# A change to a kernel

A Trainium2 kernel in Tile. Each change is traced through the code before it is run; then its result is given, and at the end why.

## The inputs

From the reference program:

~~~python
kernel_name = 'mk_gnn_resnorm_d1_gnn_r8_b42399'
_drawn_inputs = setup_inputs
def setup_inputs(seed: int=0):
    np.random.seed(seed)
    _w = jnp.asarray
    def _rec_inputs():
        import jax
        import jax.numpy as jnp
        _gk = jax.random.key(seed)
        x = -0.000202 + 1 * jax.random.normal(jax.random.fold_in(_gk, 1), (12500, 128), jnp.float32)
        _s = jax.random.randint(jax.random.fold_in(_gk, 2), (200000,), 0, 12500, jnp.int32)
        _d = jax.random.randint(jax.random.fold_in(_gk, 3), (200000,), 0, 12500, jnp.int32)
        _loop = jnp.arange(12500, dtype=jnp.int32)
        src = jnp.concatenate([_s, _d, _loop])
        dst = jnp.concatenate([_d, _s, _loop])
        _o = jnp.argsort(dst, stable=True)
        src = src[_o]
        dst = dst[_o]
        return (x, src, dst)
    x, src, dst = _rec_inputs()
    def _L0_gnn_setup():
        import jax, jax.numpy as jnp
        import numpy as np
        N_NODES = 6250
        N_EDGES = 100000
        IN_FEAT = 128
        OUT_FEAT = 128
        key = jax.random.key(seed)
        ks = jax.random.split(key, 9)
        s = 1.0 / np.sqrt(IN_FEAT)
        return {'x': jax.random.normal(ks[0], (N_NODES, IN_FEAT), dtype=jnp.float32), 'src': jax.random.randint(ks[1], (N_EDGES,), 0, N_NODES), 'dst': jax.random.randint(ks[2], (N_EDGES,), 0, N_NODES), 'W1': jax.random.uniform(ks[3], (IN_FEAT, OUT_FEAT), jnp.float32, -s, s), 'b1': jax.random.uniform(ks[4], (OUT_FEAT,), jnp.float32, -s, s), 'W2': jax.random.uniform(ks[5], (OUT_FEAT, 1), jnp.float32, -s, s), 'b2': jax.random.uniform(ks[6], (1,), jnp.float32, -s, s), 'W4': jax.random.uniform(ks[7], (IN_FEAT, OUT_FEAT), jnp.float32, -s, s), 'b4': jax.random.uniform(ks[8], (OUT_FEAT,), jnp.float32, -s, s)}
    _L0_gnn_all = _L0_gnn_setup()
    _L0_gnn_in = {k: v for k, v in _L0_gnn_all.items() if k in ('W1', 'b1', 'W2', 'b2', 'W4', 'b4')}
    del _L0_gnn_all
    return {'x': x, 'src': src, 'dst': dst, 'L0_gnn_W1': _L0_gnn_in['W1'], 'L0_gnn_b1': _L0_gnn_in['b1'], 'L0_gnn_W2': _L0_gnn_in['W2'], 'L0_gnn_b2': _L0_gnn_in['b2'], 'L0_gnn_W4': _L0_gnn_in['W4'], 'L0_gnn_b4': _L0_gnn_in['b4']}
def setup_inputs(seed=0):
    import zlib
    import numpy as np
    out = dict(_drawn_inputs(seed))
    spreads = {}
    factors = {'L0_gnn_b1': 26.638}
    for name, (base, spread) in spreads.items():
        noise = np.random.default_rng([zlib.crc32(name.encode()), seed]).standard_normal(out[name].shape)
        drawn = base * np.exp(spread * noise) if base else spread * noise
        out[name] = jnp.asarray(drawn.astype(out[name].dtype))
    for name, factor in factors.items():
        out[name] = (out[name] * factor).astype(out[name].dtype)
    return out
~~~

## The kernel

This version passes the check below. Parts that the changes do not touch are left out, as marked.

~~~python
from contextlib import ExitStack, contextmanager
import concourse.bass as bass
import concourse.tile as tile
from concourse import mybir
from concourse.bass import IndirectOffsetOnAxis, ds
from concourse.masks import make_identity
from concourse._compat import with_exitstack
# ... lines 8 to 13 stand in the diff
SP = mybir.EngineType.SP
P = 128
D = 128
K = 8
BE = K * P
SUB = 2
WB = 96
SW = 41
AW = 130
G = 4
TC = 8
TG = 7
NZ = 10
AHEAD = 4
# ... lines 28 to 33 stand in the diff
    ctx: ExitStack,
    tc: tile.TileContext,
    x: bass.AP,
    src: bass.AP,
    dst: bass.AP,
    W1: bass.AP,
    b1: bass.AP,
    W2: bass.AP,
    b2: bass.AP,
    W4: bass.AP,
    b4: bass.AP,
    out: bass.AP,
):
# ... lines 47 to 58 stand in the diff
        t = max(1, (N - n0) // P)
        p_ = min(P, (N - n0) // t)
        chunks.append((n0, p_, t))
        n0 += p_ * t
# ... lines 63 to 100 stand in the diff
    for name, v in (("b1_r", b1), ("w2_r", W2), ("b4_r", b4)):
        rows[name] = const.tile([P, D], F32, name=name)
        nc.sync.dma_start(
            rows[name], bass.AP(tensor=v.tensor, offset=v.offset, ap=[[0, P], [1, D]]))
    b4_r, b1_r, w2_r = rows["b4_r"], rows["b1_r"], rows["w2_r"]
# ... lines 106 to 111 stand in the diff
                   allow_small_or_imprecise_dtypes=True)
    iota_p = const.tile([P, 1], F32, name="iota_p")
    nc.gpsimd.iota(iota_p, pattern=[[0, 1]], base=0, channel_multiplier=1,
                   allow_small_or_imprecise_dtypes=True)
    lag = const.tile([P, P], F32, name="lag")
    nc.gpsimd.iota(lag, pattern=[[-1, P]], base=0, channel_multiplier=1,
                   allow_small_or_imprecise_dtypes=True)
    wneg = const.tile([P, D], F32, name="wneg")
    eps_c = const.tile([P, 1], F32, name="eps_c")
    nc.vector.memset(eps_c, EPS)
    ones_r = const.tile([1, P], F32, name="ones_r")
    nc.vector.memset(ones_r, 1.0)
# ... lines 124 to 136 stand in the diff
            return c
        ge = [at_least(f"ge{i}", i * SW) for i in range(4)]
        eb = [at_least(f"eb{i}", 3 * SW + i) for i in range(1, 4)]
        m12 = const.tile([P, 1], F32, name="m12")
        nc.vector.tensor_sub(m12, ge[3], ge[1])
        m2 = const.tile([P, 1], F32, name="m2")
        nc.vector.tensor_sub(m2, ge[3], ge[2])
        one_c = const.tile([P, 1], F32, name="one_c")
        nc.vector.tensor_sub(one_c, ge[3], eb[2])
        place_c = const.tile([P, 1], F32, name="place_c")
        nc.vector.tensor_add(place_c, ge[1], ge[2])
        nc.vector.tensor_scalar(place_c, place_c, -float(SW), None, op0=OP.mult)
        nc.vector.tensor_add(place_c, place_c, iota_p)
        nc.vector.scalar_tensor_tensor(place_c, ge[3], -4.0 * N, place_c, op0=OP.mult, op1=OP.add)
        yb_buf = [const.tile([P, D], F32, name=f"yb{i}") for i in range(2)]
        bh = const.tile([P, D], BF16, name="bh")
        b1_s = const.tile([P, D], F32, name="b1_s")
        e_c = const.tile([P, 1], F32, name="e_c")
        nc.vector.memset(b1_s, 0.0)
        for i in range(3):
            nc.vector.tensor_copy(bh, b1_r)
            nc.vector.tensor_scalar(e_c, iota_p, float(WB + i), None, op0=OP.is_equal)
            nc.vector.scalar_tensor_tensor(b1_s, bh, e_c, b1_s, op0=OP.mult, op1=OP.add)
# ... lines 160 to 162 left out
        behind = const.tile([P, P], F32, name="behind")
        nc.vector.memset(behind, -4.0)
        for i in range(3):
            nc.vector.tensor_copy(behind[:WB, i * SW:(i + 1) * SW], lag[:WB, :SW])
        at = behind[WB:, 3 * SW:3 * SW + 3]
        nc.vector.tensor_scalar(at, lag[WB:, 3 * SW:3 * SW + 3], float(WB - 3 * SW), 4.25,
                                op0=OP.is_equal, op1=OP.mult)
        nc.vector.tensor_scalar(at, at, -4.0, None, op0=OP.add)
        return place_c, one_c, m12, m2, yb_buf, behind
    wx_buf = [const.tile([P, K, AW], F32, name=f"wx{i}") for i in range(3)]
    for t in wx_buf:
        nc.vector.memset(t[:, :, D + 1:], 1.0)
# ... lines 175 to 191 stand in the diff
    base_c = const.tile([P, NK, SUB], F32, name="base_c")
    base_cs = base_c.rearrange("p b h -> p (b h)")
# ... lines 194 to 200 stand in the diff
        nc.vector.tensor_scalar(base_b[:, b0:b1_], base_r[:, c0:c1:SUB], float(N - WB), None,
                                op0=OP.min)
        nc.vector.tensor_copy(base_f[:, c0:c1], base_r[:, c0:c1])
        pb = ps.tile([P, G, P], F32, name="pw").rearrange("p g d -> p (g d)")[:, :c1 - c0]
        nc.tensor.matmul(pb, ones_r, base_f[:, c0:c1], start=True, stop=True)
        first = first_c[:, c0:c1]
        nc.vector.tensor_copy(first, pb)
        for h in range(SUB):
            nc.vector.tensor_scalar(base_c[:, b0:b1_, h], first[:, ::SUB], float(N - WB), None,
                                    op0=OP.min)
        nc.vector.tensor_scalar(first, first, float(N - SW), None, op0=OP.min)
        nc.vector.tensor_sub(far[:, c0:c1], first, base_cs[:, c0:c1])
        nc.vector.memset(far[WB:, c0:c1], 0.25)
        lo = max(b0, 1)
        nc.vector.tensor_sub(step_c[:, lo:b1_], base_c[:, lo:b1_, 0], base_c[:, lo - 1:b1_ - 1, 0])
    def check_bases():
        nc.vector.tensor_copy(bad[:, 0:1], base_c[:, 0:1, 0])
        nc.vector.tensor_scalar(bad[:, 1:2], base_c[:, NK - 1:, 0], -1.0, float(N - WB),
                                op0=OP.mult, op1=OP.add)
        nc.vector.tensor_reduce(bad[:, 2:3], step_c, AX.X, OP.max)
        nc.vector.tensor_scalar(bad[:, 2:3], bad[:, 2:3], -float(WB), None, op0=OP.add)
        nc.vector.tensor_reduce(bad[:, 3:4], step_c, AX.X, OP.min)
        nc.vector.tensor_scalar(bad[:, 3:4], bad[:, 3:4], -1.0, None, op0=OP.mult)
    checked = [4]
    def check(t, width):
        c = checked[0]
        checked[0] += 2
        n = t.shape[0]
        nc.vector.tensor_reduce(bad[:n, c:c + 1], t, AX.XY, OP.max)
        nc.vector.tensor_reduce(bad[:n, c + 1:c + 2], t, AX.XY, OP.min)
        nc.vector.tensor_scalar(bad[:n, c:c + 1], bad[:n, c:c + 1], -float(width - 1), None,
# ... lines 232 to 289 stand in the diff
        name="ps_h", bufs=2, space=bass.MemoryType.PSUM
    ) as ps_h, tc.tile_pool(
        name="ps_l", bufs=1, space=bass.MemoryType.PSUM
    ) as ps_l:
        parts, blocks = {}, {}
# ... lines 295 to 298 left out
        def table_load(c):
# ... lines 300 to 302 left out
            xt = xt[:, h % 2 * BE:(h % 2 + 1) * BE].rearrange("p (t d) -> p t d", d=D)
# ... lines 304 to 306 left out
        def table_chunk(c, xt):
            n0, np_, m = chunks[c]
            zt = zbuf[NX + c % 3]
            py = ps_h.tile([P, K, D], F32, name="ph")
            for g0 in range(0, m, G):
                g = min(G, m - g0)
                px = ps_l.tile([P, G, P], F32, name="pd" if g0 else "pw")
                for j in range(g):
                    nc.tensor.transpose(px[:, j, :np_], xt[:np_, g0 + j, :], ident[:np_, :np_])
                xT = tp.tile([P, G, P], F32, name="txT")
                nc.scalar.activation(xT[:, :g, :np_], px[:, :g, :np_], AF.Copy)
                for j in range(g):
                    pe = nc.tensor.matmul(py[:np_, g0 + j, :], xT[:, j, :np_], wts[:, 0, :],
                                          start=True, stop=True)
            dve = nc.vector.tensor_copy(zt[:np_, :m, :D], py[:np_, :m, :])
            act = nc.scalar.activation(zt[:np_, :m, D:], xt[:np_, :m, :], AF.Copy)
# ... lines 323 to 326 left out
        def after(instructions):
            with ExitStack() as stack:
                for i in instructions:
                    stack.enter_context(tc.issue_after(i.ins))
                yield
        def load_block(b):
            base = nc.values_load(base_b[0:1, b:b + 1], engines=[SP], min_val=0, max_val=N - WB,
                                  skip_runtime_bounds_check_because="base_b is at most N - WB")
            xw = wp.tile([P, D], F32, name="xw", bufs=5)
            nc.sync.dma_start(xw[:WB], x[ds(base, WB), :])
            blocks[b] = {"base": base, "xw": xw}
        def window(b):
            d = blocks[b]
            pw = ps_l.tile([P, G, P], F32, name="pw")[:, 0, :]
            nc.tensor.transpose(pw[:, :WB], d["xw"][:WB], ident[:WB, :WB])
            xwT = wp.tile([P, P], F32, name="xwT", bufs=4)
            nc.scalar.activation(xwT[:, :WB], pw[:, :WB], AF.Copy)
            pw = ps_l.tile([P, G, P], F32, name="pw")[:, 0, :]
            nc.tensor.matmul(pw[:WB], xwT[:, :WB], wts[:, 0, :], start=True, stop=True)
            yb = yb_buf[b % 2]
            nc.scalar.activation(yb[:WB], pw[:WB], AF.Copy)
            ns = min(SUB, NS - b * SUB)
            py = ps_l.tile([P, G, P], F32, name="pw")[:, :ns, :]
            for h in range(ns):
                pick = wp.tile([P, P], F32, name="pick")
                nc.vector.tensor_scalar(pick[:YB], behind[:YB],
                                        far[:YB, b * SUB + h:b * SUB + h + 1], None,
                                        op0=OP.is_equal)
                nc.tensor.matmul(py[:, h, :], pick[:YB], yb[:YB], start=True, stop=True)
            yh = wp.tile([P, SUB, D], BF16, name="yh")
            nc.scalar.activation(yh[:, :ns, :], py, AF.Copy)
            nc.vector.scalar_tensor_tensor(py, yh[:, :ns, :], m12, py, op0=OP.mult, op1=OP.add)
            ym = wp.tile([P, SUB, D], BF16, name="ym")
            nc.scalar.activation(ym[:, :ns, :], py, AF.Copy)
            y3 = wp.tile([P, SUB, D], BF16, name="y3")
            nc.vector.scalar_tensor_tensor(y3[:, :ns, :], ym[:, :ns, :], m2, py,
                                           op0=OP.mult, op1=OP.add)
# ... lines 364 to 372 stand in the diff
            parts[s] = {"oh": oh}
        def spread_y(s):
            d = parts[s]
            b, h = divmod(s, SUB)
            d["ph"] = ps_h.tile([P, K, D], F32, name="ph")
            for k in range(tiles(s) if s >= NH else 0):
                nc.tensor.matmul(d["ph"][:, k, :], d["oh"][:, k, :], blocks[b]["y3"][:, h, :],
# ... lines 380 to 389 stand in the diff
            b, h = divmod(s, SUB)
            for k0 in range(0, K, G):
                px = ps_l.tile([P, G, P], F32, name="pw")
                for j in range(G):
                    nc.tensor.transpose(px[:, j, :], rows_of(s)[:, k0 + j, :], ident)
                xT = tp.tile([P, G, P], F32, name="txT")
                nc.scalar.activation(xT, px, AF.Copy)
                for j in range(G):
                    ph = d["ph"][:, k0 + j, :]
                    nc.tensor.matmul(ph, d["oh"][:, k0 + j, :], blocks[b]["y3"][:, h, :],
                                     start=True, stop=False)
                    nc.tensor.matmul(ph, xT[:, j, :], wneg, start=False, stop=True)
        def weights(s):
            n = tiles(s)
            d = parts[s]
            zs = rows_of(s)
            xs = zs if s < NH else zs[:, :, D:]
            wx = wx_buf[s % 3]
            h = wp.tile([P, K, D], F32, name="h")
# ... lines 409 to 422 stand in the diff
            for k in range(n):
                scaled = nc.scalar.activation(wx[:, k, :D], xs[:, k, :], AF.Copy,
                                              scale=wx[:, k, D:D + 1])
            return summed, scaled
        def add_up(s):
            n = tiles(s)
            d = parts.pop(s)
            b, h = divmod(s, SUB)
            bd = blocks[b]
            if h == 0:
                bd["pa"] = ps_l.tile([P, AW], F32, name="pa")
                if carry[0] is not None:
                    sh = wp.tile([P, P], F32, name="sh")
                    nc.vector.tensor_scalar(sh[:WB, :WB], lag[:WB, :WB], step_c[:WB, b:b + 1],
                                            None, op0=OP.is_equal)
                    nc.tensor.matmul(bd["pa"][:WB], sh[:WB, :WB], carry[0][:WB],
# ... lines 439 to 445 stand in the diff
                                 start=False, stop=True)
            for k in range(n):
                nc.tensor.matmul(bd["pa"][:WB], d["ow"][:, k, :], wx_buf[s % 3][:, k, :],
                                 start=h == 0 and k == 0 and carry[0] is None,
                                 stop=end and k == n - 1)
            if end:
                total(b)
        def total(b):
            d = blocks.pop(b)
# ... lines 455 to 472 stand in the diff
            nc.vector.bn_aggr(mv[:WB, i, :], st[:WB])
            of.append(d["base"])
            left = NK - 1 - b
            if len(of) == LB or (left < 12 and len(of) == 2 and left != 2) or left in (0, 1, 3):
                m = len(of)
                sd = wp.tile([P, LB], F32, name="sd")
                rooted[0] = nc.scalar.activation(
                    sd[:WB, :m], mv[:WB, :m, 1], AF.Sqrt, bias=eps_c[:WB])
                nc.vector.reciprocal(sd[:WB, :m], sd[:WB, :m])
                ready.extend((base, v[:WB, j, :], mv[:WB, j, 0:1], sd[:WB, j:j + 1])
                             for j, base in enumerate(of))
                batch.clear()
            for _ in range(min(1 if left >= 12 else 3, len(ready))):
                base, vb, mean, rstd = ready.pop(0)
                o = wp.tile([P, D], F32, name="o", bufs=4)
                nc.vector.tensor_scalar(o[:WB], vb, mean, rstd, op0=OP.subtract, op1=OP.mult)
                nc.sync.dma_start(out[ds(base, WB), :], o[:WB])
            assert left or not ready
        def fetch(b):
            if b < NK:
                load_block(b)
        xts, done = [], []
        def chunk():
# ... lines 496 to 511 stand in the diff
        while len(done) < len(chunks):
            chunk()
# ... lines 514 to 524 stand in the diff
            one_hot(0)
            spread_y(0)
# ... lines 527 to 537 stand in the diff
                fetch(s // SUB + 2)
                if s + SUB < NS:
                    window(s // SUB + 1)
            if s + 1 < NS:
                spread_y(s + 1)
            if s < NS - 1:
                one_hot_w(s)
            if s == NS - 2:
                one_hot_w(s + 1)
            if s < NS:
                weighted = weights(s)
            if s + 2 < NS:
                one_hot(s + 2)
            if s > 1:
                with after(weighted if s == NS else [rooted[0]] if s > NS else []):
                    add_up(s - 2)
    bad_i = const.tile([P, 1], I32, name="bad_i")
    with tc.tile_pool(name="post_ps", bufs=1, space=bass.MemoryType.PSUM) as pps:
        one = const.tile([P, 1], F32, name="one")
        nc.vector.tensor_reduce(one, bad, AX.X, OP.max)
        pb = pps.tile([P, P], F32, name="pb2")
        nc.tensor.transpose(pb, one.to_broadcast([P, P]), ident)
        nc.vector.tensor_reduce(one, pb, AX.X, OP.max)
# ... lines 561 to 572 stand in the diff
    groups = [(t, min(TG, NF - t), P) for t in range(0, NF, TG)]
    if N % P:
        groups.append((NF, 1, N % P))
    with tc.tile_pool(name="g_dram", bufs=1, space=bass.MemoryType.DRAM) as dram:
        z = dram.tile([NR, 2 * D], F32, name="z")
        acc = dram.tile([NR, AW], F32, name="acc")
        with tc.tile_pool(name="g_pre", bufs=1) as ep:
            ZW = 3 * AW
            zero = ep.tile([P, ZW], F32, name="zero")
            nc.vector.memset(zero, 0.0)
            acc_flat = acc.rearrange("(p r) c -> p (r c)", p=P)
            for c in range(0, NR // P * AW, ZW):
                c1 = min(c + ZW, NR // P * AW)
                nc.scalar.dma_start(acc_flat[:, c:c1], zero[:, :c1 - c])
            for r in range(N, NR, P):
                n = min(P, NR - r)
                nc.scalar.dma_start(z[r:r + n, :], zero[:n, :2 * D])
        with tc.tile_pool(name="g_tab", bufs=2) as tp, tc.tile_pool(
            name="g_tab_ps", bufs=2, space=bass.MemoryType.PSUM
        ) as tps:
            for t0, nt, n in groups:
# ... lines 594 to 600 left out
                for j in range(nt):
                    px = tps.tile([P, P], F32, name="gpx")
                    nc.tensor.transpose(px[:, :n], xs[:n, j, :], ident[:n, :n])
                    xT = tp.tile([P, P], F32, name="gxT")
                    nc.scalar.activation(xT[:, :n], px[:, :n], AF.Copy)
                    py = tps.tile([P, D], F32, name="gpy")
                    nc.tensor.matmul(py[:n], xT[:, :n], wneg, start=True, stop=True)
                    nc.scalar.activation(ny[:n, j, :], py[:n], AF.Copy)
                nc.sync.dma_start(rows[:, :, :D], ny[:n, :nt, :])
        with tc.tile_pool(name="gen1", bufs=1) as g1, tc.tile_pool(
            name="gen", bufs=2
        ) as gp, tc.tile_pool(name="gen_ps", bufs=2, space=bass.MemoryType.PSUM) as gps:
            lower = g1.tile([P, P], F32, name="lower")
            nc.vector.tensor_scalar(lower, iota_row, iota_p, None, op0=OP.is_lt)
            spare = g1.tile([P, 1], F32, name="spare")
            nc.vector.tensor_scalar(spare, iota_p, float(N), None, op0=OP.add)
            b1_r = g1.tile([P, D], F32, name="b1_r")
            w2_r = g1.tile([P, D], F32, name="w2_r")
# ... lines 619 to 633 stand in the diff
                        nc.gpsimd.indirect_dma_start(
                            out=t[:n], out_offset=None, in_=z,
                            in_offset=IndirectOffsetOnAxis(ap=i[:n, k:k + 1], axis=0))
                    h = gp.tile([P, D], F32, name="gh")
                    nc.vector.tensor_sub(h[:n], zs[:n, :D], zd[:n, :D])
                    nc.vector.tensor_add(h[:n], h[:n], b1_r[:n])
                    hs = gp.tile([P, D], F32, name="ghs")
                    lg = gp.tile([P, 1], F32, name="glg")
                    nc.vector.scalar_tensor_tensor(
                        hs[:n], h[:n], 0.0, w2_r[:n], op0=OP.max, op1=OP.mult, accum_out=lg[:n])
                    m = gp.tile([P, AW], F32, name="gm")
                    nc.scalar.activation(m[:n, D:D + 1], lg[:n], AF.Sigmoid, bias=b2_c[:n])
                    nc.vector.memset(m[:n, D + 1:], 1.0)
                    nc.vector.tensor_scalar(m[:n, :D], zs[:n, D:], m[:n, D:D + 1], None,
                                            op0=OP.mult)
                    pd = gps.tile([P, P], F32, name="gpd")
                    nc.tensor.transpose(pd[:, :n], df[:n, k:k + 1].to_broadcast([n, P]),
                                        ident[:n, :n])
                    same = gp.tile([P, P], F32, name="gsame")
                    nc.vector.tensor_scalar(same[:n, :n], pd[:n, :n], df[:n, k:k + 1], None,
                                            op0=OP.is_equal)
                    pm = gps.tile([P, AW], F32, name="gpm")
                    nc.tensor.matmul(pm[:n], same[:n, :n], m[:n], start=True, stop=True)
                    a = gp.tile([P, AW], F32, name="ga")
                    nc.scalar.activation(a[:n], pm[:n], AF.Copy)
                    e = gp.tile([P, P], F32, name="ge")
                    c = gp.tile([P, 4], F32, name="gc")
                    nc.vector.scalar_tensor_tensor(
                        e[:n, :n], same[:n, :n], 1.0, lower[:n, :n], op0=OP.mult, op1=OP.mult,
                        accum_out=c[:n, 0:1])
                    nc.vector.tensor_scalar(c[:n, 1:2], c[:n, 0:1], 0.0, None, op0=OP.is_gt)
                    nc.vector.tensor_sub(c[:n, 2:3], spare[:n], df[:n, k:k + 1])
                    nc.vector.tensor_mul(c[:n, 3:4], c[:n, 1:2], c[:n, 2:3])
                    to = gp.tile([P, 1], I32, name="gto")
                    nc.vector.tensor_add(to[:n], c[:n, 3:4], df[:n, k:k + 1])
# ... lines 669 to 678 stand in the diff
            for t0, nt, n in groups:
                for j in range(nt):
                    r0 = (t0 + j) * P
                    a = fp.tile([P, AW], F32, name="fa")
# ... lines 683 to 686 left out
                    nc.tensor.transpose(px[:, :n], xs[:n], ident[:n, :n])
                    xT = fp.tile([P, P], F32, name="fxT")
                    nc.scalar.activation(xT[:, :n], px[:, :n], AF.Copy)
                    py = fps.tile([P, D], F32, name="fpy")
                    nc.tensor.matmul(py[:n], xT[:, :n], wts[:, 1, :], start=True, stop=True)
                    u = fp.tile([P, D], F32, name="fu")
                    nc.vector.tensor_add(u[:n], py[:n], b4_r[:n])
                    sw = fp.tile([P, 1], F32, name="fsw")
                    nc.vector.tensor_scalar(sw[:n], a[:n, D:D + 1], 1.0, None, op0=OP.add)
                    v = fp.tile([P, D], F32, name="fv")
                    nc.vector.scalar_tensor_tensor(
                        v[:n], xs[:n], sw[:n], a[:n, :D], op0=OP.mult, op1=OP.subtract)
                    nc.vector.scalar_tensor_tensor(
                        v[:n], u[:n], a[:n, D + 1:], v[:n], op0=OP.mult, op1=OP.add)
# ... lines 701 to 705 left out
                    nc.scalar.activation(sd[:n], mv[:n, 1:2], AF.Sqrt, bias=eps_c[:n])
                    nc.vector.reciprocal(sd[:n], sd[:n])
                    o = fp.tile([P, D], F32, name="fo")
                    nc.vector.tensor_scalar(
                        o[:n], v[:n], mv[:n, 0:1], sd[:n], op0=OP.subtract, op1=OP.mult)
                    nc.scalar.dma_start(out[r0:r0 + n, :], o[:n])
_INS = ['x', 'src', 'dst', 'L0_gnn_W1', 'L0_gnn_b1', 'L0_gnn_W2', 'L0_gnn_b2', 'L0_gnn_W4', 'L0_gnn_b4']
def kernel(**inputs):
# ... lines 714 to 718 left out
    for name in _INS:
        a = _np.ascontiguousarray(inputs[name])
        arrays[f"in_{name}_dram"] = a
        args.append(nc.dram_tensor(f"in_{name}_dram", a.shape, mybir.dt.from_np(a.dtype), kind="ExternalInput").ap())
    shape = tuple(inputs['x'].shape)
# ... lines 724 to 728 left out
~~~

## The check

Each version is built for the chip and then run in the instruction-level simulator with its race detector on. The run must end, and the outputs must be finite and agree with the reference within bounds. A version can fail by a data race, a semaphore race, a deadlock, NaN or inf, wrong values, a read of memory that it has not written, or a refusal by the build. The simulator fills memory that was never written with NaN and refuses most reads of bytes that still belong to an earlier tile. Tile gives a tile its slot at its first write; tiles of one tag take their slots in the order in which the code first writes them, while other ready work may be reordered; a deadlock over slots is found when the kernel is built.

## Change 1, to the kernel above

~~~diff
--- before.py
+++ after.py
@@ -8,6 +8,7 @@
 F32 = mybir.dt.float32
 BF16 = mybir.dt.bfloat16
 I32 = mybir.dt.int32
+U16 = mybir.dt.uint16
 AF = mybir.ActivationFunctionType
 OP = mybir.AluOpType
 AX = mybir.AxisListType
@@ -28,6 +29,10 @@
 LB = 6
 NH = 8
 FIRST = P // K
+PLAIN = 2 * FIRST
+CE = 1050
+BIG = 1 << 16
+NOT = P
 EPS = 1e-5
 @with_exitstack
 def gnn_resnorm(
@@ -47,12 +52,13 @@
     nc = tc.nc
     N = x.shape[0]
     E = src.shape[0]
-    NB = E // BE
-    TAIL = E - NB * BE
-    NS = NB + (1 if TAIL else 0)
+    E1 = PLAIN * BE
+    NS = PLAIN - (E1 - E) // CE
+    NF = PLAIN + (E - E1) // CE
+    TAIL = E - E1 - (NF - PLAIN) * CE
     NK = -(-NS // SUB)
     KT = -(-TAIL // P)
-    RT = TAIL - (KT - 1) * P
+    assert NS == NF + 1 and TAIL <= BE and SUB == 2 and N < BIG
     chunks = [(n0, P, TC) for n0 in range(0, N - P * TC + 1, P * TC)]
     n0 = len(chunks) * P * TC
     while n0 < N:
@@ -63,38 +69,52 @@
     const = ctx.enter_context(tc.tile_pool(name="const", bufs=1))
     dram = ctx.enter_context(tc.tile_pool(name="dram", bufs=1, space=bass.MemoryType.DRAM))
     z = dram.tile([N, 2 * D], F32, name="z")
-    src_i = const.tile([P, K, NS], I32, name="src_i")
-    rel = const.tile([P, K, NS], F32, name="rel")
-    off = const.tile([P, K, NS], BF16, name="off")
-    sets = [(0, FIRST), (FIRST, P - FIRST)]
-    sets += [(s0, min(P, NS - s0)) for s0 in range(P, NS, P)]
-    ep = ctx.enter_context(tc.tile_pool(name="edges", bufs=2))
-    def load(eng, edges, s0, n):
-        t = ep.tile([P, BE], I32, name="e_i")
-        full = min(s0 + n, NB) - s0
+    ep = ctx.enter_context(tc.tile_pool(name="edges", bufs=1))
+    pp = ctx.enter_context(tc.tile_pool(name="placed", bufs=2))
+    sets = [(s0, min(P, NS - s0), min(P, NF - s0)) for s0 in range(PLAIN, NS, P)]
+    placed = {0: (const.tile([P, K, PLAIN], I32, name="src0"),
+                  const.tile([P, K, PLAIN], F32, name="rel0"),
+                  const.tile([P, K, PLAIN], BF16, name="off0"))}
+    def set_of(s):
+        s0 = 0 if s < PLAIN else PLAIN + (s - PLAIN) // P * P
+        return placed[s0], s - s0
+    def load_first(edges, s0):
+        t = const.tile([P, P], I32, name="f_i")
+        nc.sync.dma_start(
+            t, edges[s0 * BE:s0 * BE + P * P].rearrange("(p e) -> p e", e=P))
+        return t
+    def load(i):
+        s0, n, full = sets[i]
+        es = ep.tile([P, CE], I32, name="es")
+        ed = ep.tile([P, CE + 1], I32, name="ed")
+        e0 = E1 + (s0 - PLAIN) * CE
         if full < n:
-            nc.vector.memset(t[:n, :], 0)
-        eng.dma_start(
-            t[:full, :], edges[s0 * BE:(s0 + full) * BE].rearrange("(s e) -> s e", e=BE))
-        if full < n:
-            eng.dma_start(
-                t[full:n, :TAIL], edges[NB * BE:E].rearrange("(s e) -> s e", s=1))
-        return t
-    def load_first(edges):
-        t = const.tile([P, P], I32, name="f_i")
-        nc.sync.dma_start(t, edges[:P * P].rearrange("(p e) -> p e", e=P))
-        return t
-    src_f = load_first(src)
+            nc.vector.memset(es[:n, :], 0)
+            nc.vector.memset(ed[:n, :], N)
+        for t, edges, m in ((es, src, CE), (ed, dst, CE + 1)):
+            nc.sync.dma_start(t[:full, :m], bass.AP(
+                tensor=edges.tensor, offset=edges.offset + e0, ap=[[CE, full], [1, m]]))
+            if full < n:
+                nc.sync.dma_start(
+                    t[full:n, :TAIL], edges[E - TAIL:E].rearrange("(s e) -> s e", s=1))
+        bb = ep.tile([P, 1], I32, name="bb")
+        with nc.allow_non_contiguous_dma(reason="each block's first dst"):
+            nc.sync.dma_start(bb[:n], bass.AP(
+                tensor=dst.tensor, offset=dst.offset + e0, ap=[[SUB * CE, n // SUB], [0, SUB], [1, 1]]))
+        return es, ed, bb
+    src_f = load_first(src, 0)
     base_r = const.tile([1, NS], I32, name="base_r")
     def load_bases(c0, c1):
+        e0, step = (c0 * BE, BE) if c0 < PLAIN else (E1, CE)
         with nc.allow_non_contiguous_dma(reason="each part's first dst"):
             nc.sync.dma_start(base_r[:, c0:c1], bass.AP(
-                tensor=dst.tensor, offset=dst.offset + c0 * BE, ap=[[0, 1], [BE, c1 - c0]]))
+                tensor=dst.tensor, offset=dst.offset + e0, ap=[[0, 1], [step, c1 - c0]]))
     load_bases(0, FIRST)
     wts = const.tile([P, 2, D], F32, name="wts")
     nc.sync.dma_start(wts[:, 0, :], W1)
-    dst_f = load_first(dst)
-    load_bases(FIRST, NS)
+    dst_f = load_first(dst, 0)
+    load_bases(FIRST, PLAIN)
+    load_bases(PLAIN, NS)
     ident = const.tile([P, P], F32, name="ident")
     make_identity(nc, ident)
     rows = {}
@@ -106,6 +126,8 @@
     b2_c = const.tile([P, 1], F32, name="b2_c")
     nc.sync.dma_start(b2_c, bass.AP(tensor=b2.tensor, offset=b2.offset, ap=[[0, P], [1, 1]]))
     nc.sync.dma_start(wts[:, 1, :], W4)
+    src_g = load_first(src, FIRST)
+    dst_g = load_first(dst, FIRST)
     ident_b = const.tile([P, P], BF16, name="ident_b")
     iota_row = const.tile([P, P], F32, name="iota_row")
     nc.gpsimd.iota(iota_row, pattern=[[1, P]], base=0, channel_multiplier=0,
@@ -124,13 +146,13 @@
     cps = ctx.enter_context(tc.tile_pool(name="ps_c", bufs=1, space=bass.MemoryType.PSUM))
     fix = cps.tile([P, 512], F32, name="fix")
     iota_f = fix[:, :WB].rearrange("p (o m) -> p o m", o=1)
-    w2_f = fix[:, P:2 * P].rearrange("p (o m) -> p o m", o=1)
+    bits = fix[:, WB:].bitcast(I32)
+    w2_f = w2_r.rearrange("p (o m) -> p o m", o=1)
     YB = WB + 3
     def constants():
         nc.vector.tensor_copy(ident_b, ident)
         nc.vector.tensor_scalar_mul(wneg, wts[:, 0, :], -1.0)
         nc.scalar.activation(fix[:, :WB], iota_row[:, :WB], AF.Copy)
-        nc.scalar.activation(fix[:, P:2 * P], w2_r, AF.Copy)
         def at_least(name, n, v=1.0):
             c = const.tile([P, 1], F32, name=name)
             nc.vector.tensor_scalar(c, iota_p, float(n), v, op0=OP.is_ge, op1=OP.mult)
@@ -175,17 +197,18 @@
     zbuf = [const.tile([P, K, 2 * D], F32, name=f"zbuf{i}") for i in range(NZ)]
     NX = NH // 2
     def tiles(s):
-        return K if s < NB else KT
+        return K if s < NF else KT
     def rows_of(s):
         if s < NH:
             t = zbuf[s // 2].rearrange("p k d -> p (k d)")[:, (s % 2) * BE:(s % 2 + 1) * BE]
             return t.rearrange("p (k d) -> p k d", d=D)
         return zbuf[(s - NH + NX) % NZ]
     def gather(s):
+        (src_i, _, _), i = set_of(s)
         for k in range(tiles(s)):
             nc.gpsimd.indirect_dma_start(
                 out=rows_of(s)[:, k, :], out_offset=None, in_=z if s >= NH else x,
-                in_offset=IndirectOffsetOnAxis(ap=src_i[:, k, s:s + 1], axis=0))
+                in_offset=IndirectOffsetOnAxis(ap=src_i[:, k, i:i + 1], axis=0))
     base_b = const.tile([1, NK], I32, name="base_b")
     base_f = const.tile([1, NS], F32, name="base_f")
     first_c = const.tile([P, NS], F32, name="first_c")
@@ -194,7 +217,7 @@
     far = const.tile([P, NS], F32, name="far")
     step_c = const.tile([P, NK], F32, name="step_c")
     nc.vector.memset(step_c[:, 0:1], 0.0)
-    bad = const.tile([P, 4 + 16 * len(sets)], F32, name="bad")
+    bad = const.tile([P, 12 + 10 * len(sets)], F32, name="bad")
     nc.vector.memset(bad, 0.0)
     def bases(c0, c1, ps):
         b0, b1_ = c0 // SUB, -(-c1 // SUB)
@@ -232,58 +255,104 @@
                                 op0=OP.add)
         nc.vector.tensor_scalar(bad[:n, c + 1:c + 2], bad[:n, c + 1:c + 2], -1.0, None,
                                 op0=OP.mult)
-    def spread(t, s0, n):
-        return t[:, s0:s0 + n].rearrange("p (o s) -> p o s", o=1).to_broadcast([P, G, n])
-    def turn(t, n, ps):
-        f = ep.tile([P, BE], F32, name="e_f", bufs=1)
-        nc.scalar.activation(f[:n, :], t[:n, :], AF.Copy)
-        for k0 in range(0, K, G):
-            pt = ps.tile([P, G, P], F32, name="pw")
-            for j in range(G):
-                k = k0 + j
-                nc.tensor.transpose(pt[:, j, :n], f[:n, k * P:(k + 1) * P], ident[:n, :n])
-            yield k0, pt[:, :, :n]
-    def place_src(i, ps, t):
-        s0, n = sets[i]
-        for k0, pt in turn(t, n, ps):
-            nc.scalar.activation(src_i[:, k0:k0 + G, s0:s0 + n], pt, AF.Copy)
-    def place_dst(i, ps, t):
-        s0, n = sets[i]
-        for k0, pt in turn(t, n, ps):
-            o = ep.tile([P, G, P], F32, name="o_f")
-            nc.vector.tensor_tensor(o[:, :, :n], pt, spread(first_c, s0, n), op=OP.subtract)
-            r = rel[:, k0:k0 + G, s0:s0 + n]
-            nc.vector.tensor_tensor(r, pt, spread(base_cs, s0, n), op=OP.subtract)
-            nc.scalar.activation(off[:, k0:k0 + G, s0:s0 + n], o[:, :, :n], AF.Copy)
-            full = min(s0 + n, NB) - s0
-            for t_, width in ((r, WB), (o[:, :, :n], SW)):
-                check(t_[:, :, :full], width)
-                if full < n:
-                    whole = min(max(KT - 1 - k0, 0), G)
-                    if whole:
-                        check(t_[:, :whole, full:], width)
-                    if k0 <= KT - 1 < k0 + G:
-                        check(t_[:RT, whole:whole + 1, full:], width)
     def first_turned(t, ps):
-        f = ep.tile([P, P], F32, name="f_f")
+        f = const.tile([P, P], F32, name="f_f")
         nc.scalar.activation(f, t, AF.Copy)
         pt = ps.tile([P, G, P], F32, name="pw")[:, 0, :]
         nc.tensor.transpose(pt, f, ident)
         return pt.rearrange("p (s k) -> p k s", k=K)
-    def place_first_src(ps):
-        return nc.scalar.activation(src_i[:, :, :FIRST], first_turned(src_f, ps), AF.Copy)
-    def place_first_dst(ps):
-        pt = first_turned(dst_f, ps)
+    def place_first_src(s0, ps, t):
+        return nc.scalar.activation(placed[0][0][:, :, s0:s0 + FIRST], first_turned(t, ps), AF.Copy)
+    def place_first_dst(s0, ps, t):
+        pt = first_turned(t, ps)
         def spread_k(t):
-            t = t[:, :FIRST].rearrange("p (o s) -> p o s", o=1)
+            t = t[:, s0:s0 + FIRST].rearrange("p (o s) -> p o s", o=1)
             return t.to_broadcast([P, K, FIRST])
-        o = ep.tile([P, K, FIRST], F32, name="f_o")
+        o = const.tile([P, K, FIRST], F32, name="f_o")
         nc.vector.tensor_tensor(o, pt, spread_k(first_c), op=OP.subtract)
-        r = rel[:, :, :FIRST]
+        r = placed[0][1][:, :, s0:s0 + FIRST]
         nc.vector.tensor_tensor(r, pt, spread_k(base_cs), op=OP.subtract)
-        nc.scalar.activation(off[:, :, :FIRST], o, AF.Copy)
+        nc.scalar.activation(placed[0][2][:, :, s0:s0 + FIRST], o, AF.Copy)
         check(r, WB)
         check(o, SW)
+    def place(i, ps, es, ed, bb):
+        s0, n, full = sets[i]
+        es, ed, bb = es[:n], ed[:n], bb[:n]
+        v = nc.vector
+        c = ep.tile([P, 6], F32, name="col")[:n]
+        d0, nxt = ed[:, 0:1], ed[:, CE:]
+        v.tensor_scalar(c[:, 0:1], d0, -float(BIG), float(NOT * BIG), op0=OP.mult, op1=OP.add)
+        v.tensor_scalar(c[:, 1:2], d0, -float(N - SW), 0.0, op0=OP.add, op1=OP.max)
+        v.tensor_scalar(c[:, 1:2], c[:, 1:2], -float(NOT), None, op0=OP.add)
+        v.tensor_scalar(c[:, 2:3], bb, float(N - WB), float(NOT), op0=OP.min, op1=OP.add)
+        v.tensor_sub(c[:, 2:3], d0, c[:, 2:3])
+        v.tensor_sub(c[:, 3:4], nxt, d0)
+        b = bad[:n, 12 + 10 * i:22 + 10 * i]
+        v.tensor_scalar(b[:, 0:1], c[:, 3:4], -float(SW - 1), None, op0=OP.add)
+        v.tensor_scalar(b[:full, 1:2], c[:full, 3:4], -1.0, float(CE - BE), op0=OP.mult, op1=OP.add)
+        v.tensor_scalar(b[:, 2:3], c[:, 2:3], -1.0, -float(NOT), op0=OP.mult, op1=OP.add)
+        v.scalar_tensor_tensor(b[:full, 3:4], c[:full, 2:3], float(NOT - WB + 1), c[:full, 3:4],
+                               op0=OP.add, op1=OP.add)
+        yield
+        t = ep.tile([P, CE], F32, name="et")[:n]
+        nc.scalar.activation(t, ed[:, :CE], AF.Identity, scale=float(BIG), bias=c[:, 0:1])
+        C = CE // 3
+        for j in range(3):
+            at = slice(j * C, (j + 1) * C)
+            step = ps.tile([P, G, P], F32, name="pw").rearrange("p g d -> p (g d)")[:n, :C]
+            v.tensor_sub(step, ed[:, j * C + 1:(j + 1) * C + 1], ed[:, at])
+            q = ep.tile([P, C], F32, name="eq")[:n]
+            v.tensor_sub(q, es[:, at], ed[:, at])
+            yield
+            v.tensor_mul(q, q, step)
+            v.scalar_tensor_tensor(t[:, at], step, 0.0, t[:, at], op0=OP.is_equal, op1=OP.mult)
+            nc.scalar.activation(step, step, AF.Square, accum_out=b[:, 4 + j:5 + j])
+            nc.scalar.activation(q, q, AF.Square, accum_out=b[:, 7 + j:8 + j])
+            yield
+        v.tensor_add(b[:, 4:5], b[:, 4:5], b[:, 5:6])
+        v.tensor_add(b[:, 4:5], b[:, 4:5], b[:, 6:7])
+        v.tensor_sub(b[:, 4:5], b[:, 4:5], c[:, 3:4])
+        v.memset(b[:, 5:7], 0.0)
+        w = ep.tile([P, CE], I32, name="ew0")[:n]
+        v.tensor_add(w, t, es)
+        yield
+        def half(w, h):
+            return w.bitcast(U16).rearrange("p (e h) -> p e h", h=2)[:, :, h]
+        for r in range(SW.bit_length()):
+            u = ep.tile([P, CE], I32, name=f"ew{1 - r % 2}")[:n]
+            m = 1 << r
+            for c0 in range(0, CE, C):
+                c2 = min(c0 + C + m, CE)
+                c1 = c2 - m
+                bit = bits[:n, :c2 - c0]
+                v.tensor_scalar(bit, w[:, c0:c2], BIG.bit_length() - 1 + r, 1,
+                                op0=OP.logical_shift_right, op1=OP.bitwise_and)
+                v.scalar_tensor_tensor(u[:, c0:c2], bit, 0.0, w[:, c0:c2],
+                                       op0=OP.is_equal, op1=OP.mult)
+                yield
+                v.copy_predicated(u[:, c0:c1], bit[:, m:m + c1 - c0], w[:, c0 + m:c1 + m])
+                yield
+            w = u
+        o = ep.tile([P, CE + 1], F32, name="ed")[:n]
+        nc.scalar.activation(o[:, :BE], half(w, 1)[:, :BE], AF.Identity, bias=c[:, 1:2])
+        t = ep.tile([P, CE], F32, name="et")[:n]
+        nc.scalar.activation(t[:, :BE], half(w, 1)[:, :BE], AF.Identity, bias=c[:, 2:3])
+        yield
+        src_i = pp.tile([P, K, P], I32, name="src_i")
+        rel = pp.tile([P, K, P], F32, name="rel")
+        off = pp.tile([P, K, P], BF16, name="off")
+        f = ep.tile([P, CE], F32, name="es")[:n]
+        nc.scalar.activation(f[:, :BE], half(w, 0)[:, :BE], AF.Copy)
+        yield
+        for e, to in ((f, src_i), (t, rel), (o, off)):
+            for k0 in range(0, K, G):
+                pt = ps.tile([P, G, P], F32, name="pw")
+                for j in range(G):
+                    nc.tensor.transpose(pt[:, j, :n], e[:, (k0 + j) * P:(k0 + j + 1) * P],
+                                        ident[:n, :n])
+                nc.scalar.activation(to[:, k0:k0 + G, :n], pt[:, :, :n], AF.Copy)
+                yield
+        placed[s0] = src_i, rel, off
     with tc.manual_schedule(engines={SP}), tc.tile_pool(name="work", bufs=2) as wp, tc.tile_pool(
         name="tab", bufs=2
     ) as tp, tc.tile_pool(
@@ -364,9 +433,10 @@
             d.update(y3=y3, xwT=xwT)
         def one_hot(s):
             n = tiles(s)
+            (_, _, off), i = set_of(s)
             pd = ps_l.tile([P, K, P], BF16, name="pd")
             for k in range(n):
-                nc.tensor.transpose(pd[:, k, :], off[:, k, s:s + 1].to_broadcast([P, P]), ident_b)
+                nc.tensor.transpose(pd[:, k, :], off[:, k, i:i + 1].to_broadcast([P, P]), ident_b)
             oh = wp.tile([P, K, P], BF16, name="oh")
             nc.vector.tensor_scalar(oh[:, :n, :], pd[:, :n, :], place_c, one_c,
                                     op0=OP.is_equal, op1=OP.max)
@@ -380,10 +450,11 @@
                                  start=True, stop=True)
         def one_hot_w(s):
             n = tiles(s)
+            (_, rel, _), i = set_of(s)
             ow = wp.tile([P, K, WB], F32, name="ow", bufs=4)
             nc.vector.tensor_tensor(
                 ow[:, :n, :], iota_f.to_broadcast([P, n, WB]),
-                rel[:, :n, s:s + 1].to_broadcast([P, n, WB]), op=OP.is_equal)
+                rel[:, :n, i:i + 1].to_broadcast([P, n, WB]), op=OP.is_equal)
             parts[s]["ow"] = ow
         def both(s):
             d = parts[s]
@@ -409,14 +480,12 @@
             if s < NH:
                 both(s)
                 nc.vector.scalar_tensor_tensor(
-                    h, d["ph"], 0.0,
-                    w2_r.rearrange("p (o m) -> p o m", o=1).to_broadcast([P, K, D]),
-                    op0=OP.max, op1=OP.mult)
+                    h, d["ph"], 0.0, w2_f.to_broadcast([P, K, D]), op0=OP.max, op1=OP.mult)
             else:
-                nc.vector.tensor_sub(h[:, :n, :], d["ph"][:, :n, :], zs[:, :n, :D])
+                ph = d["ph"][:, :n, :]
+                nc.vector.tensor_sub(ph, ph, zs[:, :n, :D])
                 nc.vector.scalar_tensor_tensor(
-                    h[:, :n, :], h[:, :n, :], 0.0, w2_f.to_broadcast([P, n, D]),
-                    op0=OP.max, op1=OP.mult)
+                    h[:, :n, :], ph, 0.0, w2_f.to_broadcast([P, n, D]), op0=OP.max, op1=OP.mult)
             lg = wp.tile([P, K], F32, name="lg")
             summed = nc.vector.tensor_reduce(lg[:, :n], h[:, :n, :], AX.X, OP.add)
             nc.scalar.activation(wx[:, :n, D], lg[:, :n], AF.Sigmoid, bias=b2_c)
@@ -439,7 +508,8 @@
                                      start=True, stop=False)
             end = h == SUB - 1 or s == NS - 1
             if end:
-                bd["pu"] = ps_l.tile([P, G, P], F32, name="pw")[:, 0, :]
+                pw = ps_l.tile([P, G, P], F32, name="pw")
+                bd["pu"], bd["own"] = pw[:, 0, :], pw[:, 1, :]
                 nc.tensor.matmul(bd["pu"][:WB], ones_r[:, :WB], b4_r[0:1, :],
                                  start=True, stop=False)
                 nc.tensor.matmul(bd["pu"][:WB], bd["xwT"][:, :WB], wts[:, 1, :],
@@ -455,18 +525,19 @@
             a = wp.tile([P, AW], F32, name="a")
             nc.scalar.activation(a[:WB], d["pa"][:WB], AF.Copy)
             carry[0] = a
-            sw = wp.tile([P, 1], F32, name="sw")
-            nc.scalar.activation(sw[:WB], a[:WB, D:D + 1], AF.Copy, bias=1.0)
-            own = fix[:WB, (2 + b % 2) * P:(3 + b % 2) * P]
-            nc.scalar.activation(own, d["xw"][:WB], AF.Copy, scale=sw[:WB])
+            sw = wp.tile([P, 2], F32, name="sw")
+            nc.scalar.activation(sw[:WB], a[:WB, D:], AF.Copy, bias=1.0)
+            deg = sw[:WB, 1:] if b * SUB >= PLAIN else a[:WB, D + 1:]
+            own = d["own"]
+            nc.scalar.activation(own[:WB], d["xw"][:WB], AF.Copy, scale=sw[:WB, 0:1])
             if not batch:
                 batch.append((wp.tile([P, LB, D], F32, name="v"),
                               wp.tile([P, LB, 2], F32, name="mv"), []))
             v, mv, of = batch[0]
             i = len(of)
-            nc.vector.tensor_sub(v[:WB, i, :], own, a[:WB, :D])
+            nc.vector.tensor_sub(v[:WB, i, :], own[:WB], a[:WB, :D])
             nc.vector.scalar_tensor_tensor(
-                v[:WB, i, :], d["pu"][:WB], a[:WB, D + 1:], v[:WB, i, :],
+                v[:WB, i, :], d["pu"][:WB], deg, v[:WB, i, :],
                 op0=OP.mult, op1=OP.add)
             st = wp.tile([P, nc.vector.BN_STATS_DIM], F32, name="st")
             nc.vector.bn_stats(st[:WB], v[:WB, i, :])
@@ -496,16 +567,16 @@
             c = len(done)
             xts.extend(table_load(i) for i in range(len(xts), min(c + 3, len(chunks))))
             done.append(table_chunk(c, xts[c]))
-        placed = place_first_src(ps_l)
+        first = place_first_src(0, ps_l, src_f)
         for s in range(AHEAD):
             gather(s)
-        with after([placed]):
+        with after([first]):
             chunk()
             chunk()
         with after(done[0]):
             bases(0, FIRST, ps_l)
         with after(done[1]):
-            place_first_dst(ps_l)
+            place_first_dst(0, ps_l, dst_f)
             place_c, one_c, m12, m2, yb_buf, behind = constants()
         fetch(0)
         fetch(1)
@@ -514,11 +585,12 @@
         with after(done[7]):
             bases(FIRST, NS, ps_l)
             check_bases()
+            place_first_src(FIRST, ps_l, src_g)
+            place_first_dst(FIRST, ps_l, dst_g)
         turns = {}
-        for i in range(1, len(sets)):
-            s = max(0, sets[i][0] - 2 * P // 3 - AHEAD) if i > 1 else 0
-            turns[s] = (i, src, place_src)
-            turns[s + 3] = (i, dst, place_dst)
+        for i, (s0, _, _) in enumerate(sets):
+            turns[PLAIN // 4 if i == 0 else s0 - P + AHEAD] = i
+        steps = iter(())
         edges = {}
         with after(done[9]):
             window(0)
@@ -527,11 +599,12 @@
             one_hot(1)
         for s in range(NS + 2):
             if s in turns:
-                i, e, f = turns[s]
-                edges[s + 5] = f, i, load(nc.sync, e, *sets[i])
+                edges[s + 3] = turns[s], load(turns[s])
             if s in edges:
-                f, i, t = edges.pop(s)
-                f(i, ps_l, t)
+                i, loaded = edges.pop(s)
+                steps = place(i, ps_l, *loaded)
+            for _ in range(4 if s < PLAIN else 1):
+                next(steps, None)
             if s + AHEAD < NS:
                 gather(s + AHEAD)
             if s % SUB == 0:
@@ -561,12 +634,11 @@
         nc.vector.tensor_scalar(bad_i, one, 0.0, None, op0=OP.is_gt)
     flag = nc.values_load(bad_i[0:1, 0:1], min_val=0, max_val=1)
     with tc.If(flag > 0):
-        any_dst(tc, x, out, src_i, rel, base_cs, wneg, wts, b1, W2, b2_c, b4_r, ident,
-                iota_row, iota_p, eps_c, NB, NS, KT, RT)
-def any_dst(tc, x, out, src_i, rel, base_cs, wneg, wts, b1, W2, b2_c, b4_r, ident,
-            iota_row, iota_p, eps_c, NB, NS, KT, RT):
+        any_dst(tc, x, out, src, dst, wneg, wts, b1, W2, b2_c, b4_r, ident, iota_row, iota_p, eps_c)
+def any_dst(tc, x, out, src, dst, wneg, wts, b1, W2, b2_c, b4_r, ident, iota_row, iota_p, eps_c):
     nc = tc.nc
     N = x.shape[0]
+    E = src.shape[0]
     NT = -(-N // P)
     NF = N // P
     NR = (NT + 1) * P
@@ -619,15 +691,17 @@
             for t, v in ((b1_r, b1), (w2_r, W2)):
                 nc.sync.dma_start(
                     t, bass.AP(tensor=v.tensor, offset=v.offset, ap=[[0, P], [1, D]]))
-            def block(s, ns):
+            def block(e0, n_k, n_p):
+                n_e = n_k * n_p
+                si = gp.tile([P, K], I32, name="gsi")
+                di = gp.tile([P, K], I32, name="gdi")
+                with nc.allow_non_contiguous_dma(reason="an edge to a partition"):
+                    for t, edges in ((si, src), (di, dst)):
+                        nc.sync.dma_start(
+                            t[:n_p, :n_k], edges[ds(e0, n_e)].rearrange("(k p) -> p k", p=n_p))
                 df = gp.tile([P, K], F32, name="gdf")
-                nc.vector.tensor_scalar(df, rel[:, :, s].rearrange("p k b -> p (k b)"),
-                                        base_cs[:, s], None, op0=OP.add)
-                di = gp.tile([P, K], I32, name="gdi")
-                nc.vector.tensor_copy(di, df)
-                si = gp.tile([P, K], I32, name="gsi")
-                nc.vector.tensor_copy(si, src_i[:, :, s].rearrange("p k b -> p (k b)"))
-                for k, n in enumerate(ns):
+                nc.vector.tensor_copy(df[:n_p, :n_k], di[:n_p, :n_k])
+                for k, n in enumerate([n_p] * n_k):
                     zs = gp.tile([P, 2 * D], F32, name="gzs")
                     zd = gp.tile([P, 2 * D], F32, name="gzd")
                     for t, i in ((zs, si), (zd, di)):
@@ -669,10 +743,13 @@
                     nc.gpsimd.indirect_dma_start(
                         out=acc, out_offset=IndirectOffsetOnAxis(ap=to[:n, :1], axis=0),
                         in_=a[:n], in_offset=None, compute_op=OP.add)
-            with tc.For_i(0, NB, 1) as s:
-                block(ds(s, 1), [P] * K)
-            if NS > NB:
-                block(ds(NB, 1), [P] * (KT - 1) + [RT])
+            whole = E // BE * BE
+            with tc.For_i(0, whole, BE) as e:
+                block(e, K, P)
+            if (E - whole) // P:
+                block(whole, (E - whole) // P, P)
+            if E % P:
+                block(E - E % P, 1, E % P)
         with tc.tile_pool(name="g_fin", bufs=2) as fp, tc.tile_pool(
             name="g_fin_ps", bufs=2, space=bass.MemoryType.PSUM
         ) as fps:
~~~

### Trace

1. Hunks in order.
 - U16 and the PLAIN/CE/BIG/NOT constants are added.
 - NS, NF and TAIL are recounted.
 - `src_i/rel/off` become `src0/rel0/off0` for 32 parts plus pool "placed" (bufs=2). Pool "edges" becomes bufs=1 with tags es, ed, bb, col, et, eq, ew0, ew1.
 - `load_first` is called four times on const tag "f_i"; bases load with two strides.
 - `fix` loses w2 and `own` and gains `bits`.
 - `bad` is resized. `turn/place_*` give way to the generator `place`, which uses PSUM tag "pw".
 - `weights` subtracts in place in `ph`. `own` moves into the "pw" tile of `pu`. `deg` gets +1 from part 32 on.
 - The fallback reads src and dst directly.

2. Counts. E=412500 and E1=32768. `(E1-E)//CE` = floor(-379732/1050) = -362, so NS=394, NF=393, TAIL=379732-361·1050=682, KT=6, NK=197. The assert holds. Sets are (32,128,128), (160,128,128), (288,106,105). The last full row starts at 410768 and its 1051 elements end at 411819, inside E.

3. Does dropping edges keep the sum? The stable sort puts each node's loop last in its run. `step` is nonzero exactly there, and `q·step` squared checks that the edge is a loop. A loop adds w·x to `own` and takes w·x away, so it cancels. The degree loses 1, and `deg = sw[:WB, 1:]` restores it for b·SUB ≥ 32. A node straddling E1 has its loop in the placed part, so +1 on the carried total is right. Closed.

4. Do 1050 edges fit 1024 slots? At least 26 removals are needed; about 33 edges per node gives 32 ± 1. If not, `b[:full, 1:2]` goes positive and the fallback runs. SW and WB are checked by columns 0 and 3; 64 nodes per block against 95 leaves margin.

5. Arithmetic of `w`. `t` = 65536·(ed-d0+128), every term a multiple of 65536 and exact. Below 2^24 the largest ordinary value is 168·65536+12499 ≈ 1.1e7, so the fp32 add and the int32 write are exact. Removed edges have a zero upper half.

6. Compaction. With unit steps, `ed-d0` equals the removals before an element. Low bit first, two kept elements never meet: the gap q-p exceeds the shift difference, and taking shifts modulo 2^k cannot make that difference larger. For r=5, m=32: c0=0 gives c2=382, c1=350; c0=700 gives c2=1050, c1=1018. `bits` has 512-96=416 columns, and 382 fit. The next chunk rewrites u[350:382] before its own predicated copy, and the earlier copy ended at 350. `copy_predicated` reads bit[m : m+c1-c0], all written. Tags alternate ew1, ew0, and r=1 takes ew0 after the first `w` is finished.

7. Leftover slots. An upper half of 0 gives rel = d0-base-128, negative, so `iota_f` matches nothing. Tail pads have ed=N: base 12404 gives rel 96, outside 0..95; off becomes 41 when d0 ≥ N-41, outside 0..40. Gather indices are es values or 0, all legal. `off` is an integer in -128..41, exact in BF16.

8. Operands. `bits` and `step` are 4-byte PSUM writes by VectorE or ScalarE, and each VectorE instruction has one PSUM tensor input; the Trainium skill says a second would read as zeros. `half` is a strided 2-byte SBUF read by ScalarE. `ph - zs` has one PSUM input.

9. PSUM sharing. `bits` shares a bank with `iota_f`; after `constants` only VectorE touches that bank. `own` shares the "pw" bank with `pu`: PE, then ScalarE, then VectorE on one tile, ordered by Tile's same-bank tracking. The Trainium skill makes two engines in one bank × quadrant an error, and that order prevents it. Banks: fix 1, ph 4, pw, pd, pa: 8.

10. Can `step` in "pw" (bufs=1) block the loop across a `yield`? `window` allocates "pw" while `step` still has later readers: `tensor_mul`, `scalar_tensor_tensor`, Square. These need only es, ed, t and q, none produced by `window` or `add_up`. They are ready work and may run ahead, which releases the slot. The es/ed loads come before those window stores on SP. No cycle is shown.

11. Timetable. There are 1+6+1+36+1+1+6 = 52 yields, so 53 calls. Set 0 starts at s=11 with 4 per trip and ends at s=24; first use is gather(32) at s=28. Set 1 runs s=39..91, needed at s=156. Set 2 runs s=167..219, needed at s=284. The third "placed" tile reuses set 0's slot after part 159 is done.

12. Tag "f_i", bufs=1. `src_g` needs `dst_f` released by `place_first_dst` after chunk 1, and `dst_g` needs `src_g` released after chunk 7. Those loads are written before the `manual_schedule` region. If the table loads sit on SP and may not pass them, this is a cycle; the engine in `table_load` is left out. As ready work outside that tag may be reordered, table loads can go first, and the printed lines force no cycle. dst_g lands before part 16 needs it, since `gather(16)` is at s=12, after the code for done[7].

13. `bb[:n]` is [n,1] while its source is [n/2,2,1]: equal element counts, 106 for n=106, in row order. Whether the builder demands equal ranks is not shown. It stays a risk, not a finding.

14. Space. Old: about 32 KiB of src_i/rel/off plus 18 KiB of edges. New: about 22.5 KiB of edges, 20 KiB placed, 3.5 KiB const. It shrinks.

15. `check` uses columns 4..11 over two first sets; `place` uses 12+10i..21+10i, and 12+30=42 columns exist. Columns 5 and 6 are cleared after use, column 4 ends at 0, and 7..9 are zero.

16. Fallback: whole=411648, then 6 columns of 128, then 84 edges from 412416; together E. Only the written corners of `si`, `di` and `df` are read.

17. Weighing: the values, indices and timetable close. Open risks are the "f_i" waits behind SP order (a build deadlock) and the rank of the `bb` transfer (a refusal); neither is forced by a printed line. The riskiest new access is `step` held in "pw" over a yield, closed by its remaining readers depending only on already loaded es and ed. A pass is the likelier forecast.

Verdict before the run: it passes the check (chance of passing: 62 in 100).

### Result

The version passed the check. It also gave the right result on a Trainium2 chip.

## Why change 1 passed

A near version deadlocked:

~~~text
DeadlockException: Deadlock detected!
Tile f_i_76 (needed by I-77, InstDMACopy from kernel.py::83) is waiting for a slot of tag 'f_i' (without tag= or offset=, a tile's tag is its name) of pool 'const' (bufs=1); all of that tag's slots are held by f_i_70.
Tile pd_438 (needed by I-439, InstMatmult from kernel.py::383) is waiting for a slot of tag 'pd' (without tag= or offset=, a tile's tag is its name) of pool 'ps_l' (bufs=1); all of that tag's slots are held by pd_411.
[cut]
~~~

From that version to this one (the hunks that bear on the fault; 6 others are left out):

~~~diff
--- before.py
+++ after.py
@@ -127,4 +127,6 @@
     nc.sync.dma_start(b2_c, bass.AP(tensor=b2.tensor, offset=b2.offset, ap=[[0, P], [1, 1]]))
     nc.sync.dma_start(wts[:, 1, :], W4)
+    src_g = load_first(src, FIRST)
+    dst_g = load_first(dst, FIRST)
     ident_b = const.tile([P, P], BF16, name="ident_b")
     iota_row = const.tile([P, P], F32, name="iota_row")
@@ -583,6 +586,6 @@
             bases(FIRST, NS, ps_l)
             check_bases()
-            place_first_src(FIRST, ps_l, src_f)
-            place_first_dst(FIRST, ps_l, dst_f)
+            place_first_src(FIRST, ps_l, src_g)
+            place_first_dst(FIRST, ps_l, dst_g)
         turns = {}
         for i, (s0, _, _) in enumerate(sets):
~~~

The easiest break was tag `f_i` in `const`, with one slot and four tiles: `src_f`, `dst_f`, `src_g`, `dst_g`. A tile gives up the slot only after its last access, here its last read. Here each is read in one place, and those reads come in load order: `place_first_src(0, ps_l, src_f)`, `place_first_dst(0, ps_l, dst_f)`, then the same two with FIRST. `src_g = load_first(src, FIRST)` and `dst_g = load_first(dst, FIRST)` keep it so.

The near version lacked those loads and called `place_first_src(FIRST, ps_l, src_f)`. That put the last read of `src_f` behind `place_first_dst(0, ps_l, dst_f)`. `dst_f` needed the slot that `src_f` held. The late read's "f_f" and "pw" tiles come after those of `place_first_dst`, which needs `dst_f`: a cycle. The message says `f_i_76` waits for `f_i_70`; likely these are `dst_f` and `src_f`. The `pd_438` line is likely fallout.

The deciding rule is tag order with slot release, from the stated Tile rules and the message. With more slots the near version would still have placed the first parts' edges again at FIRST (not run).

The trace in hindsight. Step 12 decided it: it traced the releases of `dst_f` and `src_g`, but closed on reordering past an unprinted `table_load` engine. What closes the tag itself is that no tile's last read needs the load of the tag's next tile.

Step 10 is false at "those window stores on SP": `window` issues no DMA; stores are in `total`. Step 14's "about 22.5 KiB of edges" is 22,432 bytes, 21.9 KiB; the shrinkage stands.

The pass settles step 13's `bb` shapes and step 12's SP order for this build. Step 17 called `step` in "pw" the riskiest new access and left `f_i` as an open risk; `f_i` is the place that broke in the near version. The second uses of tags "es", "ed" and "et" went untested; their earlier tiles' last reads are already written by then.

To carry over. When a change reads a one-slot Tile tile a second time, check whether that last read stands behind work that needs the tag's next tile. If it does, the build can find a slot cycle.
